# Set-up phase of the fused attention and ternary-FFN kernel: weight-load queues, scratch placement for the FC ternary masks, and the order of Vector engine set-up steps

A Trainium2 kernel in raw Bass, reviewed for correctness before it was run.

## The reference

~~~python
import numpy as np
import jax
import jax.numpy as jnp
def _softmax(x, axis=-1):
    return jax.nn.softmax(x, axis=axis)
def _gelu(x):
    return jax.nn.gelu(x, approximate=True)
def _silu(x):
    return jax.nn.silu(x)
def _sigmoid(x):
    return jax.nn.sigmoid(x)
def _layernorm(x, axis=-1, eps=1e-05):
    m = jnp.mean(x, axis=axis, keepdims=True)
    v = jnp.var(x, axis=axis, keepdims=True)
    return (x - m) / jnp.sqrt(v + eps)
def _scatter_add(tgt, idx, src, axis=0):
    return tgt.at[idx].add(src)
def _segment_sum(src, seg, n):
    return jax.ops.segment_sum(src, seg, n)
kernel_name = 'mk_prb_d1_jaxref_r4_24a59b'
def setup_inputs(seed: int=0):
    np.random.seed(seed)
    _w = jnp.asarray
    def _L0_attn_setup():
        import jax, jax.numpy as jnp
        import numpy as np
        H = 16
        key = jax.random.key(seed)
        ks = jax.random.split(key, 7)
        B, L, D, d = (1, 256, 256, 256 // H)
        s = 0.02
        return {'x': jax.random.normal(ks[0], (B, L, D), jnp.float32), 'Wq': jax.random.normal(ks[1], (D, D), jnp.float32) * s, 'Wk': jax.random.normal(ks[2], (D, D), jnp.float32) * s, 'Wv': jax.random.normal(ks[3], (D, D), jnp.float32) * s, 'Wo': jax.random.normal(ks[4], (D, D), jnp.float32) * s, 'gw': jax.random.normal(ks[5], (1, d), jnp.float32) * s, 'sw': jax.random.normal(ks[6], (1, d), jnp.float32) * s}
    _L0_attn_in = _L0_attn_setup()
    def _L0_ffn_setup():
        import jax, jax.numpy as jnp
        import numpy as np
        def _bitlinear(x, w_latent):
            scale = jax.lax.stop_gradient(jnp.clip(jnp.mean(jnp.abs(w_latent), axis=1, keepdims=True), 1e-05, None))
            tern = jnp.clip(jnp.round(w_latent / scale), -1.0, 1.0)
            w = w_latent + jax.lax.stop_gradient(tern - w_latent)
            return x @ (w * scale).T
        key = jax.random.key(seed)
        ks = jax.random.split(key, 6)
        dim, hidden, rank = (256, 1024, 16)
        B, S = (4, 1024)
        x = jax.random.normal(ks[0], (B, S, dim), dtype=jnp.float32)
        w_fc = 0.02 * jax.random.normal(ks[1], (hidden, dim), dtype=jnp.float32)
        w_proj = 0.02 * jax.random.normal(ks[2], (dim, hidden), dtype=jnp.float32)
        u = 0.02 * jax.random.normal(ks[3], (hidden, rank), dtype=jnp.float32)
        v = 0.02 * jax.random.normal(ks[4], (rank, dim), dtype=jnp.float32)
        fast_b = jax.random.normal(ks[5], (rank, rank), dtype=jnp.float32)
        gate = jnp.float32(0.05)
        return {'x': x, 'fast_b': fast_b, 'w_fc': w_fc, 'w_proj': w_proj, 'u': u, 'v': v, 'gate': gate}
    _L0_ffn_in = _L0_ffn_setup()
    _d = {'L0_attn_x': _L0_attn_in['x'], 'L0_attn_Wq': _L0_attn_in['Wq'], 'L0_attn_Wk': _L0_attn_in['Wk'], 'L0_attn_Wv': _L0_attn_in['Wv'], 'L0_attn_Wo': _L0_attn_in['Wo'], 'L0_attn_gw': _L0_attn_in['gw'], 'L0_attn_sw': _L0_attn_in['sw'], 'L0_ffn_fast_b': _L0_ffn_in['fast_b'], 'L0_ffn_w_fc': _L0_ffn_in['w_fc'], 'L0_ffn_w_proj': _L0_ffn_in['w_proj'], 'L0_ffn_u': _L0_ffn_in['u'], 'L0_ffn_v': _L0_ffn_in['v'], 'L0_ffn_gate': _L0_ffn_in['gate']}
    _x0 = _d['L0_attn_x']
    _d['L0_attn_x'] = jax.random.normal(jax.random.fold_in(jax.random.key(seed), 1), (8, 1024, 256), dtype=_x0.dtype)
    del _x0
    return _d
def reference(L0_attn_x, L0_attn_Wq, L0_attn_Wk, L0_attn_Wv, L0_attn_Wo, L0_attn_gw, L0_attn_sw, L0_ffn_fast_b, L0_ffn_w_fc, L0_ffn_w_proj, L0_ffn_u, L0_ffn_v, L0_ffn_gate):
    def _L0_attn_ref(x, Wq, Wk, Wv, Wo, gw, sw):
        import jax, jax.numpy as jnp
        import numpy as np
        H = 16
        B, L, D = x.shape
        d = D // H
        Q = (x @ Wq.T).reshape(B, L, H, d)
        K = (x @ Wk.T).reshape(B, L, H, d)
        V = (x @ Wv.T).reshape(B, L, H, d)
        KV = jnp.einsum('blhd,blhe->blhde', K, V)
        g = jax.nn.sigmoid(x.reshape(B, L, H, d) @ gw.T)
        g = jnp.clip(g, 1e-06, None)
        log_c = jnp.clip(jnp.cumsum(jnp.log(g), axis=1), -30.0, 30.0)
        Gc = (jnp.exp(log_c) + 1e-06)[..., None]
        R = jax.nn.silu(K @ sw.T)[..., None]
        S = jnp.cumsum(KV * R / Gc, axis=1) * Gc
        out = jnp.einsum('blhd,blhde->blhe', Q, S).reshape(B, L, D)
        return out @ Wo.T
    def _L0_ffn_ref(x, fast_b, w_fc, w_proj, u, v, gate):
        import jax, jax.numpy as jnp
        import numpy as np
        def _bitlinear(x, w_latent):
            scale = jax.lax.stop_gradient(jnp.clip(jnp.mean(jnp.abs(w_latent), axis=1, keepdims=True), 1e-05, None))
            tern = jnp.clip(jnp.round(w_latent / scale), -1.0, 1.0)
            w = w_latent + jax.lax.stop_gradient(tern - w_latent)
            return x @ (w * scale).T
        h = _bitlinear(x, w_fc) + gate * (x @ v.T @ fast_b.T @ u.T)
        r = jnp.maximum(h, 0.0)
        return _bitlinear(r * r, w_proj)
    x = L0_attn_x
    xn = _layernorm(x, axis=-1)
    x = x + _L0_attn_ref(xn, L0_attn_Wq, L0_attn_Wk, L0_attn_Wv, L0_attn_Wo, L0_attn_gw, L0_attn_sw) + _L0_ffn_ref(xn, L0_ffn_fast_b, L0_ffn_w_fc, L0_ffn_w_proj, L0_ffn_u, L0_ffn_v, L0_ffn_gate)
    return x
_drawn_inputs = setup_inputs
def setup_inputs(seed=0):
    import zlib
    import numpy as np
    out = dict(_drawn_inputs(seed))
    spreads = {}
    factors = {'L0_attn_Wq': 4.262,
     'L0_attn_Wk': 4.38,
     'L0_attn_Wv': 4.216,
     'L0_attn_Wo': 4.226,
     'L0_attn_gw': 8.0,
     'L0_attn_sw': 4.544,
     'L0_ffn_fast_b': 8.0,
     'L0_ffn_u': 8.0,
     'L0_ffn_v': 8.0,
     'L0_ffn_w_fc': 8.0}
    for name, (base, spread) in spreads.items():
        noise = np.random.default_rng([zlib.crc32(name.encode()), seed]).standard_normal(out[name].shape)
        drawn = base * np.exp(spread * noise) if base else spread * noise
        out[name] = jnp.asarray(drawn.astype(out[name].dtype))
    for name, factor in factors.items():
        out[name] = (out[name] * factor).astype(out[name].dtype)
    return out
~~~

## The kernel before

This version passed the check below.

Parts that the change does not touch are left out, as marked.

~~~python
from contextlib import ExitStack
import numpy as np
import concourse.bass as bass
from concourse import mybir
F32 = mybir.dt.float32
F32R = mybir.dt.float32r
F16 = mybir.dt.float16
I32 = mybir.dt.int32
ALU = mybir.AluOpType
ACT = mybir.ActivationFunctionType
AX = mybir.AxisListType
P = 128
B, L, D = 8, 1024, 256
H, HD = 16, 16
HID = 1024
RANK = 16
KT = D // P
HT = HID // P
UNIT = 256
CH = UNIT // P
NU = L // UNIT
PAIRS = H // 2
VG = D + 2 * H
WTOK = 2 * D + VG
EPS = 1e-5
(XT, QK0, VG0, QK1, VG1, KS0, QS0, CUM, QT, KS1, QS1, GCT) = range(12)
FILLS = 12
FRONT_A = (XT, VG0, VG1, CUM, QS0, QS1)
# ... lines 29 to 36 left out
def gated_attention_ternary_ffn(nc, x, w_qk, w_qkv_t, wo_t, gates, low_rank, w_fc, w_proj, shapes, out):
    x_v = x.rearrange("b l d -> (b l) d").rearrange("(t c p) d -> t p c d", c=CH, p=P)
    out_v = out.rearrange("b l d -> (b l) d").rearrange("(t c p) d -> t p c d", c=CH, p=P)
    with ExitStack() as ctx:
        def sb(name, shape, dt=F32):
            return ctx.enter_context(nc.sbuf_tensor(name, shape, dt))
        def psum(name):
            return ctx.enter_context(nc.psum_tensor(name, [P, 512], F32))
        def sem(name):
            return ctx.enter_context(nc.semaphore(name))
# ... lines 47 to 50 left out
        head_of_sb = shapes_sb[:, 3 * P:].rearrange("p (t h) -> p t h", t=KT)
        ident16 = sb("ident16", [P, P], F16)
        ones = sb("ones", [P, P])
        w_stage = sb("w_stage", [P, KT, WTOK])
# ... lines 55 to 60 left out
        wfc_l = sb("wfc_l", [P, KT, HID], F32R)
        wproj_t = sb("wproj_t", [P, HT, D], F32R)
        proj_scale = sb("proj_scale", [P, D])
        unscale = sb("unscale", [P, H])
        row_max = sb("row_max", [P, 2, KT])
        head_pow = sb("head_pow", [P, 2, KT])
        head_inv = sb("head_inv", [P, 2, KT])
        head_un = sb("head_un", [P, KT])
        gates_sb = sb("gates_sb", [P, 2, KT])
        gw_col, sw_col = gates_sb[:, 0], gates_sb[:, 1]
        sw_diag = sb("sw_diag", [P, KT, H])
        low_rank_sb = sb("low_rank_sb", [RANK, RANK + D + HID + 1])
        fbt_sb = low_rank_sb[:, 0:RANK]
        v_sb = low_rank_sb[:, RANK:RANK + D]
        ut_sb = low_rank_sb[:, RANK + D:RANK + D + HID]
        gate_sb = low_rank_sb[:, RANK + D + HID:]
        fbv = sb("fbv", [RANK, D])
        fc_scale = sb("fc_scale", [P, 3, HT])
        pj_scale = sb("pj_scale", [P, 3, KT])
        inv_proj = sb("inv_proj", [P, D])
        x_sb = sb("x_sb", [P, NU, CH, D])
        stats = sb("stats", [P, CH, 6])
        moments = sb("moments", [P, 2, CH, 2])
        neg_mean = sb("neg_mean", [P, 2, CH])
        var_eps = sb("var_eps", [P, 2, CH])
        log_var = sb("log_var", [P, 2, CH])
        guess = sb("guess", [P, 2, CH])
        newton = sb("newton", [P, 2, CH, 2])
        rstd = sb("rstd", [P, 2, CH])
        xn = sb("xn", [P, 2, CH, D])
        xt_h = sb("xt_h", [P, NU, CH, KT, P], F32R)
        xt_l = sb("xt_l", [P, NU, CH, KT, P], F32R)
        qk = sb("qk", [P, 2, CH, 2 * D])
        vg = sb("vg", [P, 2, CH, VG])
        parts = sb("parts", [P, CH, 2 * H, 4, HD], F16)
        k_stack = sb("k_stack", [P, 2, CH, PAIRS, P], F16)
        q_diag = sb("q_diag", [P, 2, CH, PAIRS, 2, P], F16)
        q_t = sb("q_t", [P, 2, CH, KT, P])
        exp_neg = sb("exp_neg", [P, CH, 2 * H])
        gate_den = sb("gate_den", [P, CH, H])
        write_den = sb("write_den", [P, CH, H])
        log_den = sb("log_den", [P, CH, H])
        before = sb("before", [P, 2, CH, H])
        log_c = sb("log_c", [P, CH, H])
        decay = sb("decay", [P, CH, H])
        write_full = sb("write_full", [P, CH, H])
        write_rec = sb("write_rec", [P, CH, H])
        write = sb("write", [P, 2, CH, H])
        decay_out = sb("decay_out", [P, CH, H])
        decay_rep = sb("decay_rep", [P, CH, D])
        decay_t = sb("decay_t", [P, 2, CH, KT, P])
        v_pad = sb("v_pad", [P, 2, CH, H, 2 * HD])
        masked = sb("masked", [P, 4, 512])
        state = sb("state", [P, KT, P])
        state_diag = sb("state_diag", [P, KT, P])
        attn = sb("attn", [P, CH, KT, P])
        attn_h = sb("attn_h", [P, 2, CH, KT, P], F32R)
        attn_l = sb("attn_l", [P, 2, CH, KT, P], F32R)
        relu_sq = sb("relu_sq", [P, 4, 512])
        relu, sq = relu_sq[:, 0:2], relu_sq[:, 2:4]
        sq_h = sb("sq_h", [P, 4, 512], F32R)
        sq_l = sb("sq_l", [P, 4, 512], F32R)
        y_both = sb("y_both", [P, 4, CH, D])
        y_scaled, y_out = y_both[:, 0:2], y_both[:, 2:4]
        fc_nat = relu_sq[:].rearrange("p g n -> p (g n)").rearrange("p (t n) -> p t n", t=HT)
        pj_nat = masked[:].rearrange("p g n -> p (g n)").rearrange("p (t n) -> p t n", t=KT)
        qk_nat = y_both[:, 0:2]
        spare_a, spare_b = (y_both[:, g:g + 2].rearrange("p g c n -> p (g c n)").bitcast(F16) for g in (0, 2))
        fc_below, fc_abs = (s.rearrange("p (t n) -> p t n", t=HT) for s in (spare_a, spare_b))
        pj_below = spare_b.rearrange("p (t n) -> p t n", t=KT)
        fc_diag = qk[:, 1].rearrange("p c n -> p (c n)").rearrange("p (t n) -> p t n", t=HT)
        front_a = psum("front_a")
        front_b = psum("front_b")
        score_bank = [psum("score_a"), psum("score_b")]
        attn_bank = psum("attn_bank")
        hid_bank = [psum("hid_a"), psum("hid_b")]
        y_bank = psum("y_bank")
        x_loaded = [sem(f"x_loaded{i}") for i in range(NU)]
        heads_loaded = sem("heads_loaded")
        tokens_w_loaded = sem("tokens_w_loaded")
        fc_loaded = sem("fc_loaded")
        proj_loaded = sem("proj_loaded")
        wo_loaded = sem("wo_loaded")
        zeroed = sem("zeroed")
        setup_v = sem("setup_v")
        setup_pe = sem("setup_pe")
        abs_sums_done = sem("abs_sums_done")
        fc_diag_done = sem("fc_diag_done")
        below_done = sem("below_done")
        wtok_h_done = sem("wtok_h_done")
        ffn_fill = sem("ffn_fill")
        ffn_h_done = sem("ffn_h_done")
        stats_done = sem("stats_done")
        moments_done = sem("moments_done")
        ln_ready = sem("ln_ready")
        log_var_done = sem("log_var_done")
        guess_done = sem("guess_done")
        newton_step = sem("newton_step")
        rstd_done = sem("rstd_done")
        xn_done = sem("xn_done")
        front_full = sem("front_full")
        xt_h_done = sem("xt_h_done")
        xt_l_done = sem("xt_l_done")
        qk_done = sem("qk_done")
        vg_done = sem("vg_done")
        part_h_done = sem("part_h_done")
        part_l_done = sem("part_l_done")
        parts_done = sem("parts_done")
        k_stack_done = sem("k_stack_done")
        q_diag_done = sem("q_diag_done")
        q_t_done = sem("q_t_done")
        exp_neg_done = sem("exp_neg_done")
        dens_done = sem("dens_done")
        log_den_done = sem("log_den_done")
        before_step = sem("before_step")
        log_c_done = sem("log_c_done")
        decay_done = sem("decay_done")
        write_step = sem("write_step")
        write_done = sem("write_done")
        decay_out_done = sem("decay_out_done")
        decay_rep_done = sem("decay_rep_done")
        decay_t_done = sem("decay_t_done")
        v_pad_done = sem("v_pad_done")
        score_full = sem("score_full")
        mask_done = sem("mask_done")
        values_done = sem("values_done")
        attn_full = sem("attn_full")
        attn_done = sem("attn_done")
        state_done = sem("state_done")
        state_diag_done = sem("state_diag_done")
        attn_h_done = sem("attn_h_done")
        attn_l_done = sem("attn_l_done")
        hid_full = sem("hid_full")
        relu_done = sem("relu_done")
        sq_done = sem("sq_done")
        sq_h_done = sem("sq_h_done")
        sq_l_done = sem("sq_l_done")
        proj_done = sem("proj_done")
        y_full = sem("y_full")
        y_scaled_done = sem("y_scaled_done")
        y_out_done = sem("y_out_done")
        stored = [sem("stored_even"), sem("stored_odd")]
        V_ROW_MAX, V_HEAD_SCALES, V_SW_DIAG, V_W_STAGE, V_SMALL_READ, V_FC_SCALES, V_PJ_SCALES, V_WTOK, V_FC_TERNARY = (
            1, 5, 6, 7, 10, 12, 14, 16, 17)
        V_PJ_TERNARY, V_FC_LOW, V_DONE = 18, 22, 27
        PE_HEAD_SUM, PE_SMALL = 1, 2
        fc_banks = [hid_bank[0], hid_bank[1], y_bank, attn_bank]
        proj_banks = [*score_bank, *hid_bank]
        def heads_bc(ap, n):
            return ap.unsqueeze(len(ap.shape)).to_broadcast([*ap.shape, n])
        def v_heads(par, c, first, count):
            flat = v_pad[:, par, c].rearrange("p h x -> p (h x)")[:, first * 2 * HD:(first + count) * 2 * HD]
            return flat.rearrange("p (g s e) -> p g s e", s=4, e=HD)[:, :, 0:4:3, :]
        block = ctx.enter_context(nc.Block())
        @block.sync
        def _(sp):
            def load(b, u):
                if not exists(b):
                    return
                if started(upto(b, u, 1, 0) - NU):
                    sp.wait_ge(y_out_done, upto(b, u, 1, 0) - NU)
                sp.dma_start(x_sb[:, u], x_v[b * NU + u]).then_inc(x_loaded[u], 16)
            def store(b, u):
                if not exists(b):
                    return
                sp.wait_ge(y_out_done, upto(b, u, 1, 0))
                sp.dma_start(out_v[b * NU + u], y_out[:, u % 2]).then_inc(stored[u % 2], 16)
            def slot(b, u):
                load(*unit_after(b, u, 3))
                store(*unit_after(b, u, -1))
            load(0, 0)
            sp.dma_start(shapes_sb[:], shapes).then_inc(heads_loaded, 16)
            sp.dma_start(gates_sb[:], gates.rearrange("g p t -> p g t")).then_inc(heads_loaded, 16)
            sp.dma_start(qk_nat, w_qk.rearrange("w (t p) n -> p w t n", p=P)).then_inc(heads_loaded, 16)
            sp.dma_start(w_stage[:, :, 0:3 * D], w_qkv_t.rearrange("(t p) n -> p t n", p=P)).then_inc(tokens_w_loaded, 16)
            sp.dma_start(low_rank_sb[:], low_rank).then_inc(tokens_w_loaded, 16)
            sp.dma_start(wo_stage[:], wo_t.rearrange("(t p) n -> p t n", p=P)).then_inc(wo_loaded, 16)
            load(0, 1)
            load(0, 2)
            for u in range(NU):
                slot(0, u)
            with sp.Fori(1, B - 1) as b:
                for u in range(NU):
                    slot(b, u)
            for u in range(NU):
                slot(B - 1, u)
            slot(B, 0)
            for par in range(2):
                sp.wait_ge(stored[par], 16 * B * NU // 2)
        @block.gpsimd
        def _(pool):
            def waits_to_normalise(b, u):
                if not exists(b):
                    return
                pool.wait_ge(rstd_done, upto(b, u, 1, 0))
                if started(upto(b, u, FILLS, XT) - 2 * FILLS):
                    pool.wait_ge(front_full, upto(b, u, FILLS, XT) - 2 * FILLS)
            def normalise(b, u):
                if not exists(b):
                    return
                for c in range(CH):
                    nc.gpsimd.tensor_scalar(xn[:, u % 2, c], x_sb[:, u, c], neg_mean[:, u % 2, c:c + 1],
                                            rstd[:, u % 2, c:c + 1], ALU.add, ALU.mult).then_inc(xn_done, 1)
            def values_and_decay(b, u):
                if not exists(b):
                    return
                par = u % 2
                pool.wait_ge(write_done, upto(b, u, 1, 0))
                pool.wait_ge(vg_done, upto(b, u, CH, CH - 1))
                pb, pu = unit_after(b, u, -2)
                if exists(pb):
                    pool.wait_ge(attn_full, upto(pb, pu, CH, CH - 1))
                for c in range(CH):
                    if c == CH - 1:
                        pool.wait_ge(decay_out_done, upto(b, u, 1, 0))
                        if started(upto(b, u, FILLS, GCT) - FILLS):
                            pool.wait_ge(front_full, upto(b, u, FILLS, GCT) - FILLS)
                    val = vg[:, par, c, 0:D].rearrange("p (g s e) -> p g s e", s=2, e=HD)
                    fac = heads_bc(write[:, par, c], HD).rearrange("p (g s) e -> p g s e", s=2)
                    nc.gpsimd.tensor_tensor(v_heads(par, c, 0, H), val, fac, ALU.mult).then_inc(v_pad_done, 1)
                nc.gpsimd.tensor_scalar(decay_rep[:].rearrange("p c (h e) -> p (c h) e", e=HD),
                                        heads_bc(decay_out[:].rearrange("p c h -> p (c h)"), HD), 1.0, 1.0,
                                        ALU.mult, ALU.mult).then_inc(decay_rep_done, 1)
            def diagonal_state(b, u, c):
                if not exists(b):
                    return
                pool.wait_ge(state_done, upto(b, u, CH, c))
                if (u, c) != (NU - 1, CH - 1):
                    nc.gpsimd.tensor_tensor(state_diag[:], state[:],
                                            same_head_sb.unsqueeze(1).to_broadcast([P, KT, P]),
                                            ALU.mult).then_inc(state_diag_done, 1)
            def attn_parts(b, u, c):
                if not exists(b):
                    return
                pb, pu = unit_after(b, u, -2)
                if exists(pb):
                    pool.wait_ge(y_full, upto(pb, pu, 1, 0))
# ... lines 298 to 332 left out
            nc.gpsimd.memset(q_diag[:], 0.0).then_inc(zeroed, 1)
            pool.wait_ge(setup_v, V_FC_SCALES)
            below(fc_nat, HT, fc_scale, fc_below)
            pool.wait_ge(setup_v, V_PJ_SCALES)
            below(pj_nat, KT, pj_scale, pj_below)
            pool.wait_ge(zeroed, 4)
            slot(-1, NU - 1)
# ... lines 340 to 348 left out
        def _(act):
# ... lines 350 to 403 left out
            def keys_stacked(b, u, c):
# ... lines 405 to 408 left out
                if exists(pb):
                    act.wait_ge(score_full, upto(pb, pu, 4 * CH, 4 * CH - 1))
                nc.scalar.activation(k_stack[:, u % 2, c], bank[:].bitcast(F16).rearrange("p (g n) -> p g n", g=PAIRS),
                                     ACT.Copy).then_inc(k_stack_done, 1)
            def queries_stacked(b, u, c):
# ... lines 414 to 418 left out
                for half in range(2):
                    rows = slice(64 * half, 64 * half + 64)
                    nc.scalar.activation(q_diag[rows, u % 2, c, :, half, :],
                                         bank[rows].bitcast(F16).rearrange("p (g n) -> p g n", g=PAIRS),
                                         ACT.Copy).then_inc(q_diag_done, 1)
            def query_t(b, u):
# ... lines 425 to 465 left out
                squares(*prev, 1)
                squares(*prev, 2)
                rstd_guess(*after)
                decay_exp(*nxt)
                query_t(*nxt)
                squares(*prev, 3)
                keys_stacked(*nxt, 1)
                queries_stacked(*nxt, 1)
                decay_transposed(*nxt)
                xt_high(*after)
            def abs_sums(nat, tiles, scales, scratch):
                for t in range(tiles):
                    last = nc.scalar.activation(scratch[:, t], nat[:, t], ACT.Abs, accum_out=scales[:, 0, t:t + 1])
                last.then_inc(abs_sums_done, 1)
            def fc_diagonals():
                act.wait_ge(heads_loaded, 16 * 3)
                act.wait_ge(setup_v, V_FC_SCALES)
                for t in range(HT):
                    last = nc.scalar.activation(fc_diag[:, t], ident_sb, ACT.Copy, scale=fc_scale[:, 0, t:t + 1])
                last.then_inc(fc_diag_done, 1)
            def token_weights_high():
                act.wait_ge(setup_v, V_W_STAGE)
                nc.scalar.activation(wtok_h[:], w_stage[:], ACT.Copy).then_inc(wtok_h_done, 1)
            def fc_high(i):
                act.wait_ge(ffn_fill, i + 1)
                nc.scalar.activation(wfc_h[:, i // 2, 512 * (i % 2):512 * (i % 2) + 512], fc_banks[i][:],
                                     ACT.Copy).then_inc(ffn_h_done, 1)
            def proj_taken(i):
                act.wait_ge(ffn_fill, 4 + i + 1)
                nc.scalar.activation(wproj_t[:, 2 * i:2 * i + 2, :], proj_banks[i][:].rearrange("p (t n) -> p t n", t=2),
                                     ACT.Copy).then_inc(ffn_h_done, 1)
            def set_up():
                first, second = (0, 0), (0, 1)
                rstd_guess(*first)
                act.wait_ge(fc_loaded, 16)
                abs_sums(fc_nat, HT, fc_scale, fc_abs)
                act.wait_ge(proj_loaded, 16)
                act.wait_ge(abs_sums_done, 1)
                abs_sums(pj_nat, KT, pj_scale, pj_below)
                xt_high(*first)
                token_weights_high()
                fc_diagonals()
                projected(*first, 0)
                projected(*first, 1)
                gate_exp(*first)
                gate_log(*first)
                fc_high(0)
                fc_high(1)
                keys_stacked(*first, 0)
                queries_stacked(*first, 0)
                fc_high(2)
                fc_high(3)
                rstd_guess(*second)
                decay_exp(*first)
                proj_taken(0)
                query_t(*first)
                proj_taken(1)
                keys_stacked(*first, 1)
                queries_stacked(*first, 1)
                proj_taken(2)
                proj_taken(3)
                decay_transposed(*first)
                xt_high(*second)
            nc.scalar.preload_act_table_set("natural_log_exp_and_others")
            act.dma_start(fc_nat, w_fc.rearrange("(t p) n -> p t n", p=P)).then_inc(fc_loaded, 16)
            act.dma_start(pj_nat, w_proj.rearrange("(t p) n -> p t n", p=P)).then_inc(proj_loaded, 16)
            set_up()
            for u in range(NU):
                slot(0, u)
            with act.Fori(1, B - 1) as b:
                for u in range(NU):
                    slot(b, u)
            for u in range(NU):
                slot(B - 1, u)
            slot(B, 0)
        @block.vector
        def _(dve):
            steps = [0]
            def count(ins):
                steps[0] += 1
                ins.then_inc(setup_v, 1)
            def step(ins):
                count(ins)
                dve.wait_ge(setup_v, steps[0])
            def head_scales():
                step(nc.vector.tensor_reduce(row_max[:].rearrange("p w t -> p (w t)"),
                                             qk_nat.rearrange("p w t n -> p (w t) n"), AX.X, ALU.max,
                                             apply_absolute_value=True))
                assert steps[0] == V_ROW_MAX
                dve.wait_ge(setup_pe, PE_HEAD_SUM)
                pow2 = head_pow[:].rearrange("p w t -> p (w t)")
                step(nc.vector.tensor_scalar(pow2, score_bank[0][:, 0:2 * KT], 1e-30, None, ALU.max))
                step(nc.vector.tensor_scalar(pow2.bitcast(I32), pow2.bitcast(I32), 0x7F800000, None, ALU.bitwise_and))
                step(nc.vector.reciprocal(head_inv[:].rearrange("p w t -> p (w t)"), pow2))
                count(nc.vector.tensor_tensor(head_un[:], head_pow[:, 0], head_pow[:, 1], ALU.mult))
                assert steps[0] == V_HEAD_SCALES
                nc.vector.tensor_scalar(sw_diag[:, 0], head_of_sb[:, 0], sw_col[:, 0:1], None, ALU.mult)
                count(nc.vector.tensor_scalar(sw_diag[:, 1], head_of_sb[:, 1], sw_col[:, 1:2], None, ALU.mult))
                assert steps[0] == V_SW_DIAG
            def token_weights():
                for t in range(KT):
                    nc.vector.tensor_scalar(w_stage[:, t, 3 * D:3 * D + H], head_of_sb[:, t], gw_col[:, t:t + 1], None,
                                            ALU.mult)
                dve.wait_ge(setup_pe, PE_SMALL)
                nc.vector.tensor_copy(w_stage[:, :, 3 * D + H:WTOK],
                                      hid_bank[1][:, 0:KT * H].rearrange("p (t h) -> p t h", t=KT))
                dve.wait_ge(tokens_w_loaded, 16 * 2)
                cols = w_stage[:, :, 0:2 * D]
                count(nc.vector.tensor_tensor(cols, cols, hid_bank[0][:].unsqueeze(1).to_broadcast([P, KT, 2 * D]),
                                              ALU.mult))
                assert steps[0] == V_W_STAGE
                count(nc.vector.tensor_scalar(unscale[:], score_bank[1][:, 0:H], 1.0 / HD, None, ALU.mult))
                count(nc.vector.tensor_copy(fbv[:], score_bank[0][0:RANK, 0:D]))
                count(nc.vector.tensor_scalar(ut_sb, ut_sb, gate_sb[:, 0:1], None, ALU.mult))
                assert steps[0] == V_SMALL_READ
            def scales_of(scales, width):
                step(nc.vector.tensor_scalar(scales[:, 0], scales[:, 0], 1.0 / width, 1e-5, ALU.mult, ALU.max))
                nc.vector.tensor_scalar(scales[:, 1], scales[:, 0], 0.5, None, ALU.mult)
                count(nc.vector.tensor_scalar(scales[:, 2], scales[:, 0], -0.5, None, ALU.mult))
            def ternary(nat, tiles, scales, low):
                for t in range(tiles):
                    last = nc.vector.scalar_tensor_tensor(out=nat[:, t], in0=nat[:, t], scalar=scales[:, 1, t:t + 1],
                                                          in1=low[:, t], op0=ALU.is_gt, op1=ALU.subtract)
                count(last)
            def fc_low(i):
                cols = wfc_h[:, i // 2, 512 * (i % 2):512 * (i % 2) + 512]
                dve.wait_ge(ffn_h_done, i + 1)
                count(nc.vector.tensor_tensor(wfc_l[:, i // 2, 512 * (i % 2):512 * (i % 2) + 512], fc_banks[i][:],
                                              cols.bitcast(F32), ALU.subtract))
            def output_weights():
                dve.wait_ge(ffn_fill, 9)
                step(nc.vector.tensor_copy(proj_scale[:], y_bank[:, 0:D]))
                step(nc.vector.reciprocal(inv_proj[:], proj_scale[:]))
                dve.wait_ge(wo_loaded, 16)
                step(nc.vector.tensor_tensor(wo_stage[:], wo_stage[:], inv_proj[:].unsqueeze(1).to_broadcast([P, KT, D]),
                                             ALU.mult))
                step(nc.vector.tensor_copy(wo_h[:], wo_stage[:]))
                count(nc.vector.tensor_tensor(wo_l[:], wo_stage[:], wo_h[:].bitcast(F32), ALU.subtract))
                assert steps[0] == V_DONE
            def set_up():
                first, second = (0, 0), (0, 1)
                nc.vector.memset(before[:], 0.0)
                stats_of(*first)
                waits_for_stats(*first)
                moments_of(*first)
                scalars_of(*first)
                refine_rstd(*first)
                dve.wait_ge(heads_loaded, 16 * 3)
                nc.vector.tensor_copy(ident16[:], ident_sb)
                head_scales()
                token_weights()
                dve.wait_ge(abs_sums_done, 1)
                scales_of(fc_scale, D)
                assert steps[0] == V_FC_SCALES
                dve.wait_ge(abs_sums_done, 2)
                scales_of(pj_scale, HID)
                assert steps[0] == V_PJ_SCALES
                xt_low(*first)
                dve.wait_ge(wtok_h_done, 1)
                for t in range(KT):
                    count(nc.vector.tensor_tensor(wtok_l[:, t], w_stage[:, t], wtok_h[:, t].bitcast(F32), ALU.subtract))
                assert steps[0] == V_WTOK
                dve.wait_ge(below_done, 1)
                ternary(fc_nat, HT, fc_scale, fc_below)
                assert steps[0] == V_FC_TERNARY
                qk_parts(*first, 0)
                dve.wait_ge(below_done, 2)
                ternary(pj_nat, KT, pj_scale, pj_below)
                assert steps[0] == V_PJ_TERNARY
                dens(*first)
                qk_parts(*first, 1)
                sums_before(*first)
                stats_of(*second)
                waits_for_stats(*second)
                moments_of(*second)
                scalars_of(*second)
                fc_low(0)
                fc_low(1)
                fc_low(2)
                fc_low(3)
                clip_log(*first)
                assert steps[0] == V_FC_LOW
                refine_rstd(*second)
                decays(*first)
                output_weights()
                xt_low(*second)
            def stats_of(b, u):
                if not exists(b):
                    return
                dve.wait_ge(x_loaded[u], (b + 1) * 16)
                for c in range(CH):
                    last = nc.vector.bn_stats(stats[:, c], x_sb[:, u, c])
                last.then_inc(stats_done, 1)
            def waits_for_stats(b, u):
                if not exists(b):
                    return
                dve.wait_ge(stats_done, upto(b, u, 1, 0))
            def moments_of(b, u):
                if not exists(b):
                    return
                for c in range(CH):
                    last = nc.vector.bn_aggr(moments[:, u % 2, c], stats[:, c])
                last.then_inc(moments_done, 1)
            def scalars_of(b, u):
                if not exists(b):
                    return
                par = u % 2
                pb, pu = unit_after(b, u, -2)
                if exists(pb):
                    dve.wait_ge(xn_done, upto(pb, pu, CH, CH - 1))
                dve.wait_ge(moments_done, upto(b, u, 1, 0))
                nc.vector.tensor_scalar(neg_mean[:, par], moments[:, par, :, 0], -1.0, None, ALU.mult)
                nc.vector.tensor_scalar(var_eps[:, par], moments[:, par, :, 1], EPS, None, ALU.add).then_inc(ln_ready, 1)
            def refine_rstd(b, u):
                if not exists(b):
                    return
                par = u % 2
                y, a = guess[:, par], var_eps[:, par]
                sqr, corr = newton[:, par, :, 0], newton[:, par, :, 1]
                dve.wait_ge(guess_done, upto(b, u, 1, 0))
                dve.wait_ge(ln_ready, upto(b, u, 1, 0))
                nc.vector.tensor_tensor(sqr, y, y, ALU.mult).then_inc(newton_step, 1)
                dve.wait_ge(newton_step, upto(b, u, 2, 0))
                nc.vector.scalar_tensor_tensor(out=corr, in0=sqr, scalar=-0.5, in1=a, op0=ALU.mult,
                                               op1=ALU.mult).then_inc(newton_step, 1)
                dve.wait_ge(newton_step, upto(b, u, 2, 1))
                nc.vector.scalar_tensor_tensor(out=rstd[:, par], in0=corr, scalar=1.5, in1=y, op0=ALU.add,
                                               op1=ALU.mult).then_inc(rstd_done, 1)
            def xt_low(b, u):
                if not exists(b):
                    return
                dve.wait_ge(xt_h_done, upto(b, u, 1, 0))
                nc.vector.tensor_tensor(xt_l[:, u], front_a[:].rearrange("p (c t n) -> p c t n", c=CH, t=KT),
                                        xt_h[:, u].bitcast(F32), ALU.subtract).then_inc(xt_l_done, 1)
            def qk_parts(b, u, c):
                if not exists(b):
                    return
# ... lines 703 to 710 left out
                nc.vector.tensor_copy(k[:, :, 1, :], k[:, :, 2, :]).then_inc(parts_done, 1)
            def dens(b, u):
                if not exists(b):
                    return
# ... lines 715 to 719 left out
                nc.vector.tensor_scalar(write_den[:], exp_neg[:, :, H:2 * H], 1.0, None, ALU.add).then_inc(dens_done, 1)
            def sums_before(b, u):
                if not exists(b):
                    return
# ... lines 724 to 812 left out
            def slot(b, u):
# ... lines 814 to 817 left out
                mask(b, u, 0, 3)
                qk_parts(*nxt, 0)
                stats_of(*after)
                split_squares(*prev, 0)
                qk_parts(*nxt, 1)
                dens(*nxt)
                chunk_out(b, u, 0)
                waits_for_stats(*after)
# ... lines 826 to 828 left out
                scalars_of(*after)
                sums_before(*nxt)
                split_squares(*prev, 1)
                mask(b, u, 1, 2)
# ... lines 833 to 851 left out
        def _(pe):
            mm = nc.tensor.matmul
            def head_products():
                pe.wait_ge(heads_loaded, 16 * 3)
                pe.wait_ge(setup_v, V_ROW_MAX)
                mm(score_bank[0][:, 0:2 * KT], same_head_sb, row_max[:].rearrange("p w t -> p (w t)"),
                   start=True, stop=True).then_inc(setup_pe, 1)
                pe.wait_ge(setup_v, V_SW_DIAG)
                for i in range(2 * KT):
                    col = head_inv[:, i // KT, i % KT:i % KT + 1]
                    mm(hid_bank[0][:, i * P:i * P + P], col.to_broadcast([P, P]), ident_sb, start=True, stop=True)
                for m in range(KT):
                    for t in range(KT):
                        mm(hid_bank[1][:, m * H:m * H + H], qk_nat[:, 1, t, m * P:m * P + P], sw_diag[:, t],
                           start=(t == 0), stop=(t == KT - 1))
                for t in range(KT):
# ... lines 868 to 889 left out
            def set_up():
                first, second = (0, 0), (0, 1)
                head_products()
                tokens_t(*first)
                pe.wait_ge(setup_v, V_WTOK)
                project(*first, 0)
                project(*first, 1)
                pe.wait_ge(fc_diag_done, 1)
                pe.wait_ge(setup_v, V_FC_TERNARY)
                fc_weights(0)
                fc_weights(1)
# ... lines 901 to 953 left out
            def stack_keys(b, u, c):
                if not exists(b):
                    return
                bank = front_b[:].bitcast(F16)
                pe.wait_ge(parts_done, upto(b, u, CH, c))
                if c == 0:
# ... lines 960 to 967 left out
            def stack_queries(b, u, c):
                if not exists(b):
                    return
                bank = front_a[:].bitcast(F16)
                if c == 0:
                    pe.wait_ge(vg_done, upto(b, u, CH, 1))
# ... lines 974 to 1008 left out
            def scores(b, u, c, g):
# ... lines 1010 to 1016 left out
                for i in range(2):
                    last = mm(score_bank[g % 2][:, i * 2 * P:(i + 1) * 2 * P], k_stack[:, par, c, 2 * g + i],
                              q_diag[:, par, c, 2 * g + i].rearrange("p s n -> p (s n)"), start=True, stop=True)
                last.then_inc(score_full, 1)
# ... lines 1021 to 1141 left out
def kernel(**inputs):
# ... lines 1143 to 1146 left out
    arrays = {
        "x": a["L0_attn_x"],
        "w_qk": np.stack([a["L0_attn_Wq"], a["L0_attn_Wk"]]),
        "w_qkv_t": np.concatenate([a[f"L0_attn_W{w}"].T for w in "qkv"], axis=1),
        "wo_t": a["L0_attn_Wo"].T,
        "gates": np.stack([np.tile(a[f"L0_attn_{w}w"].reshape(HD), H).reshape(KT, P).T for w in "gs"]),
# ... lines 1153 to 1161 left out
    args = [nc.dram_tensor(k, v.shape, mybir.dt.from_np(v.dtype), kind="ExternalInput").ap() for k, v in arrays.items()]
    out = nc.dram_tensor("out_y", (B, L, D), F32, kind="ExternalOutput").ap()
# ... lines 1164 to 1167 left out
~~~

## The change

The change shortens the set-up before the first unit. The Q/K weight and gate loads move from the SP queue to the head of the ACT queue, and the activation-table preload is issued after the DMA starts. The FC ternary scales are computed before the token weights so that GpSimd can start its `below` pass sooner; the FC mask therefore moves out of the memory it shared with `qk_nat` and into the idle half `k_stack[:, 1]`. The Vector engine also runs the first unit's `dens`, `qk_parts(*first, 1)` and `sums_before` before it waits for the projection masks.

~~~diff
--- before.py
+++ after.py
@@ -124,11 +124,12 @@
         y_scaled, y_out = y_both[:, 0:2], y_both[:, 2:4]
         fc_nat = relu_sq[:].rearrange("p g n -> p (g n)").rearrange("p (t n) -> p t n", t=HT)
         pj_nat = masked[:].rearrange("p g n -> p (g n)").rearrange("p (t n) -> p t n", t=KT)
         qk_nat = y_both[:, 0:2]
-        spare_a, spare_b = (y_both[:, g:g + 2].rearrange("p g c n -> p (g c n)").bitcast(F16) for g in (0, 2))
-        fc_below, fc_abs = (s.rearrange("p (t n) -> p t n", t=HT) for s in (spare_a, spare_b))
-        pj_below = spare_b.rearrange("p (t n) -> p t n", t=KT)
+        fc_below = k_stack[:, 1].rearrange("p c g n -> p (c g n)").rearrange("p (t n) -> p t n", t=HT)
+        spare = y_both[:, 2:4].rearrange("p g c n -> p (g c n)").bitcast(F16)
+        fc_abs = spare.rearrange("p (t n) -> p t n", t=HT)
+        pj_below = spare.rearrange("p (t n) -> p t n", t=KT)
         fc_diag = qk[:, 1].rearrange("p c n -> p (c n)").rearrange("p (t n) -> p t n", t=HT)
         front_a = psum("front_a")
         front_b = psum("front_b")
         score_bank = [psum("score_a"), psum("score_b")]
@@ -199,10 +200,10 @@
         y_full = sem("y_full")
         y_scaled_done = sem("y_scaled_done")
         y_out_done = sem("y_out_done")
         stored = [sem("stored_even"), sem("stored_odd")]
-        V_ROW_MAX, V_HEAD_SCALES, V_SW_DIAG, V_W_STAGE, V_SMALL_READ, V_FC_SCALES, V_PJ_SCALES, V_WTOK, V_FC_TERNARY = (
-            1, 5, 6, 7, 10, 12, 14, 16, 17)
+        V_ROW_MAX, V_HEAD_SCALES, V_SW_DIAG, V_FC_SCALES, V_W_STAGE, V_SMALL_READ, V_PJ_SCALES, V_WTOK, V_FC_TERNARY = (
+            1, 5, 6, 8, 9, 12, 14, 16, 17)
         V_PJ_TERNARY, V_FC_LOW, V_DONE = 18, 22, 27
         PE_HEAD_SUM, PE_SMALL = 1, 2
         fc_banks = [hid_bank[0], hid_bank[1], y_bank, attn_bank]
         proj_banks = [*score_bank, *hid_bank]
@@ -229,10 +230,8 @@
                 load(*unit_after(b, u, 3))
                 store(*unit_after(b, u, -1))
             load(0, 0)
             sp.dma_start(shapes_sb[:], shapes).then_inc(heads_loaded, 16)
-            sp.dma_start(gates_sb[:], gates.rearrange("g p t -> p g t")).then_inc(heads_loaded, 16)
-            sp.dma_start(qk_nat, w_qk.rearrange("w (t p) n -> p w t n", p=P)).then_inc(heads_loaded, 16)
             sp.dma_start(w_stage[:, :, 0:3 * D], w_qkv_t.rearrange("(t p) n -> p t n", p=P)).then_inc(tokens_w_loaded, 16)
             sp.dma_start(low_rank_sb[:], low_rank).then_inc(tokens_w_loaded, 16)
             sp.dma_start(wo_stage[:], wo_t.rearrange("(t p) n -> p t n", p=P)).then_inc(wo_loaded, 16)
             load(0, 1)
@@ -525,11 +524,13 @@
                 proj_taken(2)
                 proj_taken(3)
                 decay_transposed(*first)
                 xt_high(*second)
-            nc.scalar.preload_act_table_set("natural_log_exp_and_others")
+            act.dma_start(qk_nat, w_qk.rearrange("w (t p) n -> p w t n", p=P)).then_inc(heads_loaded, 16)
+            act.dma_start(gates_sb[:], gates.rearrange("g p t -> p g t")).then_inc(heads_loaded, 16)
             act.dma_start(fc_nat, w_fc.rearrange("(t p) n -> p t n", p=P)).then_inc(fc_loaded, 16)
             act.dma_start(pj_nat, w_proj.rearrange("(t p) n -> p t n", p=P)).then_inc(proj_loaded, 16)
+            nc.scalar.preload_act_table_set("natural_log_exp_and_others")
             set_up()
             for u in range(NU):
                 slot(0, u)
             with act.Fori(1, B - 1) as b:
@@ -612,12 +613,12 @@
                 refine_rstd(*first)
                 dve.wait_ge(heads_loaded, 16 * 3)
                 nc.vector.tensor_copy(ident16[:], ident_sb)
                 head_scales()
-                token_weights()
                 dve.wait_ge(abs_sums_done, 1)
                 scales_of(fc_scale, D)
                 assert steps[0] == V_FC_SCALES
+                token_weights()
                 dve.wait_ge(abs_sums_done, 2)
                 scales_of(pj_scale, HID)
                 assert steps[0] == V_PJ_SCALES
                 xt_low(*first)
@@ -628,14 +629,14 @@
                 dve.wait_ge(below_done, 1)
                 ternary(fc_nat, HT, fc_scale, fc_below)
                 assert steps[0] == V_FC_TERNARY
                 qk_parts(*first, 0)
+                dens(*first)
+                qk_parts(*first, 1)
+                sums_before(*first)
                 dve.wait_ge(below_done, 2)
                 ternary(pj_nat, KT, pj_scale, pj_below)
                 assert steps[0] == V_PJ_TERNARY
-                dens(*first)
-                qk_parts(*first, 1)
-                sums_before(*first)
                 stats_of(*second)
                 waits_for_stats(*second)
                 moments_of(*second)
                 scalars_of(*second)
~~~

## The check

The check is the build for the chip, then a run in the instruction-level simulator with its race detector on. The run must end, and the outputs must be finite and agree with the reference within bounds. The ways it can end:

A. it passes
B. a data race: two accesses to the same memory (SBUF, PSUM or DRAM) that nothing orders, a PSUM bank conflict among them
C. a semaphore race: a wait that different increments can meet, or an increment or clear that is not ordered with a wait and can change what the wait sees
D. deadlock or hang: instructions wait on each other for ever, whether the build finds the cycle, the simulator stops, or the run times out
E. NaN or inf turns up in an output or on the way
F. wrong values: finite, but they differ from the reference by more than the check allows
G. a read of memory that was never written or still holds another tile's data, or an access out of bounds
H. the build refuses the kernel: no space, an operand or instruction that the hardware rules do not allow, or a check of the builder such as low-precision accumulation
I. the chip stops the program with an error

## The review, before the run

**FC mask scratch.** `fc_below` used to lie over `qk_nat`. That was safe only because `V_FC_SCALES` came after `token_weights()`, which waits for `PE_SMALL`. GpSimd now starts `below(fc_nat, ...)` at step 8, when PE may still be reading `qk_nat[:, 1, t, ...]`, so the old place would have raced.

- The new place is `k_stack[:, 1]`: 2·8·128 = 2048 fp16 elements, equal to HT·D = 8·256. It is contiguous and already F16.
- GpSimd writes it, and DVE reads it after `dve.wait_ge(below_done, 1)`.
- Set-up calls `keys_stacked` only for `first`, which writes `k_stack[:, 0]`.
- The first later writer of half 1 is `keys_stacked` for unit (0,1), whose `score_full` wait is skipped. ACT has already passed `fc_high`, which waits on `ffn_fill`. PE fills that only after `pe.wait_ge(setup_v, V_FC_TERNARY)`, so the write follows both the mask write and its last read.

**Other scratch.** `fc_abs` and `pj_below` stay in `y_both[:, 2:4]`. ACT orders its two uses with `act.wait_ge(abs_sums_done, 1)`. GpSimd writes `pj_below` only after `V_PJ_SCALES`, which follows `abs_sums_done` 2. `qk_nat` now has `y_both[:, 0:2]` to itself until `y_scaled` is written, long after PE's head products.

**`setup_v` count.**
- Row max is 1, three steps and a count reach 5, and `sw_diag` is 6.
- `scales_of(fc_scale)` adds two, giving 8.
- The token-weight multiply is 9, and the three small reads reach 12.
- The projection scales reach 14, `wtok_l` 16, FC ternary 17 and projection ternary 18.
- `fc_low` reaches 22 and `output_weights` 27.

Every constant matches, and the asserts would catch a slip. All increments are on DVE.

**Waits on moved steps.** ACT waits for `V_W_STAGE` (9) and then `V_FC_SCALES` (8), which is harmless. GpSimd needs only `fc_scale` and `fc_nat` at step 8. PE's FC fills wait for 17, which still covers the reads of `hid_bank` and `score_bank` and the writes of `fbv` and `ut_sb`.

**Deadlock.**
- DVE now waits for `abs_sums_done` 1 before `token_weights`. ACT reaches that sum after `rstd_guess(*first)` and `fc_loaded`, neither of which needs token weights.
- `dens(*first)` needs `gate_exp`, which needs both `projected` calls. These depend on PE `project` after `V_WTOK`, already signalled.
- `sums_before` appears to need `gate_log`, which ACT issues before `fc_high(0)` and which needs `dens`, earlier on DVE.
- Nothing on that chain waits for step 18.
- GpSimd's second `below` needs only step 14, so `below_done` 2 arrives regardless.

**DMA semaphore.** `heads_loaded` now receives 16 from SP and 32 from ACT. Every visible waiter (PE, DVE, `fc_diagonals`) asks for `16 * 3`, the total, so no subset of the three loads can satisfy it. By the Trainium skill's DMA page, same-queue DMAs had no completion order either, and splitting the queues removes no guarantee that these waits for the total need. The destinations `gates_sb` and `qk_nat` have no earlier writer. Neither transfer casts or accumulates, so HWDGE can carry it.

**Table preload.** It still precedes every ACTIVATE, because `set_up()` follows it.

**Same-engine hazards.** `memset(before)` is followed by many `setup_v` self-waits before `sums_before`. Moving `dens` and `qk_parts` past the ternary touches disjoint buffers (`parts`, `gate_den`, `write_den` against `masked`).

**Numerics.** No formula, dtype or operand changes. Only places and order do.

**Least trusted place.** `heads_loaded`, now fed from two queues, together with the elided code. A hidden wait for a partial count of it, or a hidden reliance on `V_FC_SCALES` coming after `V_SMALL_READ`, would break. The visible consumers show neither.

Chances: A 0.90, B 0.04, C 0.02, D 0.015, E 0.003, F 0.007, G 0.005, H 0.008, I 0.002.

Forecast: A.

## The result

The version passed the check.

## Which parts matter

Each of these was run through the same check:

- the change without its part at lines 128 to 130 (from `spare_a, spare_b = (y_both[:, g:g + 2].rearrange("p g c n -> p (g c n)`) of the kernel before: failed with a data race ("RaceCondition: Single-core race (core 0) / WRITE(y_both) without proper synchronization with prior op READ(y_both) which is PE instruction #6, but this WRITE is only synchronized with PE instructions through #1. / Prior Instruction I-3382 :  PE Matmult out=[dt.float32@hid_b_set:[[512, 128], [1, 16]]] in=[dt.float32@sw_diag_set:[[32, 128], [1, 16]], dt.float32@y_both_set+512:[[2048, 128], [1, 128]]] start_tensor_calc=True stop_tensor_calc=False tile_size=(128, 128) tile_position=(0, 0) ")
- the change without its part at lines 203 to 204 (from `V_ROW_MAX, V_HEAD_SCALES, V_SW_DIAG, V_W_STAGE, V_SMALL_READ, V_FC_SCA`) of the kernel before: was refused by the build ("AssertionError:  /   line 1165, in kernel: gated_attention_ternary_ffn(nc, *args, out) /   line 542, in gated_attention_ternary_ffn: @block.vector")
- the change without its part at lines 233 to 532 (from `sp.dma_start(gates_sb[:], gates.rearrange("g p t -> p g t")).then_inc(`) of the kernel before: passed the check

## Why

The riskiest place is the memory of the FC mask. The change moves `scales_of(fc_scale, D)` ahead of `token_weights()`, so `V_FC_SCALES` falls from step 12 to step 8. GpSimd starts the mask at `pool.wait_ge(setup_v, V_FC_SCALES)`.

In the old order, step 12 implied that DVE had passed `dve.wait_ge(setup_pe, PE_SMALL)` in `token_weights()`. Of the waits on `setup_pe`, step 8 implies only the one for `PE_HEAD_SUM`, which sits on PE's first matmul. PE may then still be reading `qk_nat`, which is `y_both[:, 0:2]`.

The run with the old scratch lines shows this. The detector reports a write to `y_both` "only synchronized with PE instructions through #1", against a read by "PE instruction #6". Counting `head_products`, #1 is the head sum. The four broadcasts of `for i in range(2 * KT)` are #2 to #5, and #6 is the first product that reads `qk_nat[:, 1, t, m * P:m * P + P]`. The printed operand agrees: `y_both_set+512` is the start of `y_both[:, 1]`, with `start_tensor_calc=True stop_tensor_calc=False`. The message does not name the writer. That it is the `below` pass into the old `fc_below` is read from the code.

The new home, `k_stack[:, 1]`, holds 2·8·128 = 2048 fp16 values per partition, which is HT·D = 8·256. Three lines order its uses:
- DVE reads the mask after `dve.wait_ge(below_done, 1)`.
- PE passes `pe.wait_ge(setup_v, V_FC_TERNARY)` before `fc_weights(0)`. ACT waits for those fills in `act.wait_ge(ffn_fill, i + 1)`.
- Set-up calls `keys_stacked` only for `first`, which writes half 0. The first stacking of half 1 comes in a slot, after all of ACT's `set_up()`.

The second place is the step constants. The new order counts 1, 5, 6, then 8 for the FC scales, 9 for the weight multiply, 12 for the small reads, then 14, 16, 17 and 18. With the old tuple the build stopped with an AssertionError in the vector block. By count, the first mismatch is `assert steps[0] == V_FC_SCALES`, with 8 against 12.

The third place is the loads. `heads_loaded` still totals 48, and the waits printed ask for `16 * 3`, so one queue or two makes no difference to them. The version without this part also passed, so correctness does not depend on it.

The last place is `dens`, `qk_parts(*first, 1)` and `sums_before` moved ahead of `ternary(pj_nat, ...)`. A cycle would need one of them to depend on step 18. On ACT, `gate_exp` and `gate_log` come before every `proj_taken`. Part of the PE order is left out, and there the completed run is the evidence.

Neither move on the Vector engine was left out by itself, so the effect of each alone is not run. No timing is shown, so whether set-up got shorter is not settled.

## On a chip

The simulator pass covers the result and the ordering its race detector follows, and no chip run is shown. The Trainium skill's DMA page says that DMAs issued from different engines share the same 16 DMA engines, so splitting the loads over two queues may save only issue time. Any gain from the reordering remains to be measured.

## The review in hindsight

The forecast was right. The deciding step was the first one: "GpSimd now starts `below(fc_nat, ...)` at step 8, when PE may still be reading `qk_nat[:, 1, t, ...]`, so the old place would have raced." The run with the old scratch reported that read of `y_both`. The review then closed the new place by following `V_FC_TERNARY` through `ffn_fill` to ACT, instead of trusting that half 1 of `k_stack` looked idle.

The recount of `setup_v` was also borne out: the old constants were refused by the build.

The review put its least trust in `heads_loaded` fed from two queues, together with the elided code. The runs show the kernel passing with and without that part, while the scratch move was the part whose absence raced. The sum in the review itself, 16 from SP and 32 from ACT against `16 * 3`, already closed the doubt over the visible waits.

## What to carry to other kernels

When a producer's signal is moved earlier, list every wait that the old position implied, including waits on a third engine, and check each buffer whose reuse rested on them. Here the early start on GpSimd passed the check with a new scratch buffer; the same reorder with the old alias raced with a matmul's read. When milestones are numbered by counting, recount them after a reorder and keep build-time asserts on them, since such an assert stopped the stale numbering here.
